# Three expert groups per attention step: new ring order, engine programs and load positions, fewer and larger lead-zeroing stores

A Trainium2 kernel in raw Bass, reviewed for correctness before it was run.

## The reference

~~~python
import numpy as np
import jax
import jax.numpy as jnp
def _softmax(x, axis=-1):
    return jax.nn.softmax(x, axis=axis)
def _gelu(x):
    return jax.nn.gelu(x, approximate=True)
def _silu(x):
    return jax.nn.silu(x)
def _sigmoid(x):
    return jax.nn.sigmoid(x)
def _layernorm(x, axis=-1, eps=1e-05):
    m = jnp.mean(x, axis=axis, keepdims=True)
    v = jnp.var(x, axis=axis, keepdims=True)
    return (x - m) / jnp.sqrt(v + eps)
def _scatter_add(tgt, idx, src, axis=0):
    return tgt.at[idx].add(src)
def _segment_sum(src, seg, n):
    return jax.ops.segment_sum(src, seg, n)
kernel_name = 'mk_adaln_d1_jaxref_r8_4af303'
def setup_inputs(seed: int=0):
    np.random.seed(seed)
    _w = jnp.asarray
    def _L0_attn_setup():
        import jax, jax.numpy as jnp
        import numpy as np
        D = 128
        H = 16
        HD = D // H
        EPS = 1e-06
        def _rmsnorm(x, w):
            xf = x.astype(jnp.float32)
            var = jnp.mean(xf * xf, axis=-1, keepdims=True)
            return (w * (xf * jax.lax.rsqrt(var + EPS))).astype(x.dtype)
        key = jax.random.key(seed)
        ks = jax.random.split(key, 10)
        B, N = (2, 256)
        s = 0.02
        return {'x': jax.random.normal(ks[0], (B, N, D), jnp.float32), 'Wq': jax.random.normal(ks[1], (D, D + H), jnp.float32) * s, 'bq': jnp.zeros((D + H,), jnp.float32), 'Wk': jax.random.normal(ks[2], (D, D), jnp.float32) * s, 'bk': jnp.zeros((D,), jnp.float32), 'Wv': jax.random.normal(ks[3], (D, D), jnp.float32) * s, 'bv': jnp.zeros((D,), jnp.float32), 'Wo': jax.random.normal(ks[4], (D, D), jnp.float32) * s, 'bo': jnp.zeros((D,), jnp.float32), 'qn_w': jnp.ones((HD,), jnp.float32), 'kn_w': jnp.ones((HD,), jnp.float32)}
    _L0_attn_in = _L0_attn_setup()
    def _L0_ffn_setup():
        import jax, jax.numpy as jnp
        import numpy as np
        TOP_K = 2
        key = jax.random.key(seed)
        k1, k2, k3 = jax.random.split(key, 3)
        B, S, H, E, D = (4, 128, 128, 32, 128)
        x = jax.random.normal(k1, (B, S, H), dtype=jnp.float32)
        router_w = jax.random.normal(k2, (E, H), dtype=jnp.float32) * (1.0 / np.sqrt(H))
        bound = float(np.sqrt(6.0 / ((1.0 + 0.01 ** 2) * H)))
        expert_weights = jax.random.uniform(k3, (E, H, D), dtype=jnp.float32, minval=-bound, maxval=bound)
        return {'x': x, 'router_w': router_w, 'expert_weights': expert_weights}
    _L0_ffn_in = _L0_ffn_setup()
    _L0_c = _w((lambda *s: np.random.randn(*s).astype(np.float32) * 0.05)(32, 128))
    _L0_wmod = _w((lambda *s: np.random.randn(*s).astype(np.float32) * 0.05)(128, 6 * 128) * 128 ** (-0.5))
    _d = {'L0_attn_x': _L0_attn_in['x'], 'L0_attn_Wq': _L0_attn_in['Wq'], 'L0_attn_bq': _L0_attn_in['bq'], 'L0_attn_Wk': _L0_attn_in['Wk'], 'L0_attn_bk': _L0_attn_in['bk'], 'L0_attn_Wv': _L0_attn_in['Wv'], 'L0_attn_bv': _L0_attn_in['bv'], 'L0_attn_Wo': _L0_attn_in['Wo'], 'L0_attn_bo': _L0_attn_in['bo'], 'L0_attn_qn_w': _L0_attn_in['qn_w'], 'L0_attn_kn_w': _L0_attn_in['kn_w'], 'L0_ffn_router_w': _L0_ffn_in['router_w'], 'L0_ffn_expert_weights': _L0_ffn_in['expert_weights'], 'L0_c': _L0_c, 'L0_wmod': _L0_wmod}
    _x0 = _d['L0_attn_x']
    _d['L0_attn_x'] = jax.random.normal(jax.random.fold_in(jax.random.key(seed), 1), (32, 256, 128), dtype=_x0.dtype)
    del _x0
    return _d
def reference(L0_attn_x, L0_attn_Wq, L0_attn_bq, L0_attn_Wk, L0_attn_bk, L0_attn_Wv, L0_attn_bv, L0_attn_Wo, L0_attn_bo, L0_attn_qn_w, L0_attn_kn_w, L0_ffn_router_w, L0_ffn_expert_weights, L0_c, L0_wmod):
    def _L0_attn_ref(x, Wq, bq, Wk, bk, Wv, bv, Wo, bo, qn_w, kn_w):
        import jax, jax.numpy as jnp
        import numpy as np
        D = 128
        H = 16
        HD = D // H
        EPS = 1e-06
        def _rmsnorm(x, w):
            xf = x.astype(jnp.float32)
            var = jnp.mean(xf * xf, axis=-1, keepdims=True)
            return (w * (xf * jax.lax.rsqrt(var + EPS))).astype(x.dtype)
        B, N, _ = x.shape
        qg = x @ Wq + bq
        Q, gate = (qg[..., :D], qg[..., D:])
        K = x @ Wk + bk
        V = x @ Wv + bv
        Q = Q.reshape(B, N, H, HD).transpose(0, 2, 1, 3)
        K = K.reshape(B, N, H, HD).transpose(0, 2, 1, 3)
        V = V.reshape(B, N, H, HD).transpose(0, 2, 1, 3)
        Q = _rmsnorm(Q, qn_w)
        K = _rmsnorm(K, kn_w)
        scores = jnp.einsum('bhqd,bhkd->bhqk', Q, K) / jnp.sqrt(jnp.float32(HD))
        attn = jax.nn.softmax(scores.astype(jnp.float32), axis=-1).astype(Q.dtype)
        out = jnp.einsum('bhqk,bhkd->bhqd', attn, V)
        out = out.transpose(0, 2, 1, 3)
        out = out * jax.nn.sigmoid(gate)[..., None]
        out = out.reshape(B, N, D)
        return out @ Wo + bo
    def _L0_ffn_ref(x, router_w, expert_weights):
        import jax, jax.numpy as jnp
        import numpy as np
        TOP_K = 2
        B, S, H = x.shape
        E = router_w.shape[0]
        T = B * S
        logits = jnp.einsum('bsh,eh->bse', x, router_w)
        rw = jax.nn.softmax(logits, axis=-1).reshape(T, E)
        x_flat = x.reshape(T, H)
        vals, idx = jax.lax.top_k(rw, TOP_K)
        w_masked = jnp.zeros_like(rw).at[jnp.arange(T)[:, None], idx].set(vals)
        def body(acc, we):
            w_e, W_e = we
            return (acc + x_flat * w_e[:, None] @ W_e, None)
        out_flat, _ = jax.lax.scan(body, jnp.zeros((T, H), dtype=x.dtype), (w_masked.T, expert_weights))
        return out_flat.reshape(B, S, H)
    x = L0_attn_x
    mod = (_silu(L0_c) @ L0_wmod).reshape(L0_c.shape[0], 6, 1, -1)
    sa, ca, ga, sb, cb, gb = (mod[:, 0], mod[:, 1], mod[:, 2], mod[:, 3], mod[:, 4], mod[:, 5])
    ga = (2 * (ga >= 0) - 1) * jnp.maximum(jnp.abs(ga), 0.25)
    gb = (2 * (gb >= 0) - 1) * jnp.maximum(jnp.abs(gb), 0.25)
    h = _layernorm(x, axis=-1) * (1 + ca) + sa
    x = x + ga * _L0_attn_ref(h, L0_attn_Wq, L0_attn_bq, L0_attn_Wk, L0_attn_bk, L0_attn_Wv, L0_attn_bv, L0_attn_Wo, L0_attn_bo, L0_attn_qn_w, L0_attn_kn_w)
    h = _layernorm(x, axis=-1) * (1 + cb) + sb
    x = x + gb * _L0_ffn_ref(h, L0_ffn_router_w, L0_ffn_expert_weights)
    return x
_drawn_inputs = setup_inputs
def setup_inputs(seed=0):
    import zlib
    import numpy as np
    out = dict(_drawn_inputs(seed))
    spreads = {'L0_attn_bq': (0.0, 0.8),
     'L0_attn_bk': (0.0, 2.0),
     'L0_attn_bv': (0.0, 0.8),
     'L0_attn_bo': (0.0, 0.3),
     'L0_attn_qn_w': (1.0, 0.6),
     'L0_attn_kn_w': (1.0, 0.6)}
    factors = {'L0_attn_Wq': 8.0, 'L0_attn_Wk': 8.0, 'L0_attn_Wv': 8.0, 'L0_attn_Wo': 8.0}
    for name, (base, spread) in spreads.items():
        noise = np.random.default_rng([zlib.crc32(name.encode()), seed]).standard_normal(out[name].shape)
        drawn = base * np.exp(spread * noise) if base else spread * noise
        out[name] = jnp.asarray(drawn.astype(out[name].dtype))
    for name, factor in factors.items():
        out[name] = (out[name] * factor).astype(out[name].dtype)
    return out
~~~

## The kernel before

This version passed the check below.

Parts that the change does not touch are left out, as marked.

~~~python
import numpy as np
import concourse.bass as bass
import concourse.mybir as mybir
F32 = mybir.dt.float32
BF16 = mybir.dt.bfloat16
I32 = mybir.dt.int32
U32 = mybir.dt.uint32
ALU = mybir.AluOpType
ACT = mybir.ActivationFunctionType
AX = mybir.AxisListType
P = 128
NB, NT = 32, 256
TB = NT // P
H, HD = 16, 8
E, TOPK = 32, 2
TOK = NB * NT
QKVG = 3 * P + H
TERMS = (3, 2, 1)
ROWS = HD * sum(TERMS)
MROW = P - 2
GROUPS = H // 4
VW = 32
CUTS = (0, 6, 12, 18, 25, 32)
SETS = 3
UR = P
UG = 4
PS, PD = 2, 2
XB = 4
YB = 4
FB = 4
MIX = 2 * TB + 1
REGION = UR + NT * max(hi - lo for lo, hi in zip(CUTS, CUTS[1:]))
ROWS_E = E * REGION
TABLE_STEPS = 10
LEADS = 8
HEADS = TB * 2 * H
MEANS = HEADS + 2 * TB
IOTAS = 9 + 2 * (len(CUTS) - 1)
class Chunk:
    def __init__(self, c):
        self.c, self.par, self.set = c, c % 2, c % SETS
        self.lo, self.hi = CUTS[c], CUTS[c + 1]
        self.least = TOPK * (self.hi - self.lo) * NT // UR
        most = (TOPK * (self.hi - self.lo) * NT + E * (UR - 1)) // UR
        self.groups = -(-most // UG)
        self.units = self.groups * UG
        self.start = self.hi + 8
        assert self.units <= P and self.units - self.least <= E
CHUNKS = [Chunk(c) for c in range(len(CUTS) - 1)]
def chunk_of(n):
    return next(k for k in CHUNKS if k.lo <= n < k.hi)
LN_EPS, RMS_EPS = 1e-5, 1e-6
MEAN_SCALE = (LN_EPS / RMS_EPS / HD) ** 0.5
W_SCALE = (LN_EPS / RMS_EPS) ** 0.5
SCALE = float(HD) ** -0.5
PR = 8
DEPTH = 9
LAG = 5
DRAIN = NB + 3
INNER, LAST = CHUNKS[:-1], CHUNKS[-1]
STEPS = NB + DEPTH - 1
def schedule():
    groups, g, free, behind = {}, 0, 0, []
    for k in INNER:
        k.base, at, local = g, max(k.start, free), 0
        while local < k.groups and at < DRAIN + 3:
            n = min(PS if at < DRAIN else PD, k.groups - local)
            groups[at] = (k, [(g + i, local + i) for i in range(n)])
            g, local, at = g + n, local + n, at + 1
        assert k is INNER[-1] or local == k.groups
        behind += [(k, g + i, local + i) for i in range(k.groups - local)]
        g += k.groups - local
        k.end = free = at if local == k.groups else STEPS
    LAST.base = g
    behind += [(LAST, g + i, i) for i in range(LAST.groups)]
    combined, n = {}, 0
    for s in range(STEPS):
        if n < LAST.lo and s > chunk_of(n).end:
            combined[s] = n
            n += 1
    return groups, combined, behind
GROUPS_IN, COMBINED_IN, BEHIND = schedule()
COMBINED = len(COMBINED_IN)
def groups_of(s):
    return GROUPS_IN[s][1] if s in GROUPS_IN else []
def groups_until(g, i):
    return (g - i + XB - 1) // XB
def combined_in(s):
    return COMBINED_IN.get(s)
def ring_order():
    order = []
    def heads(n, hs):
        if 0 <= n < NB:
            order.extend(("head", n, h) for h in hs)
    for s in range(DRAIN):
        g = [group for group, _ in groups_of(s)]
        heads(s - 3, [3])
        if len(groups_of(s - 1)) > 1:
            order.append(("out", groups_of(s - 1)[1][0]))
        heads(s - 3, range(4, 8))
        order.extend(("in", x) for x in g[:1])
        heads(s - 3, range(8, 13))
        order.extend(("out", x) for x in g[:1])
        heads(s - 3, [13, 14])
        order.extend(("in", x) for x in g[1:])
        heads(s - 3, [15])
        heads(s - 2, range(3))
    return order
RING = ring_order()
PLACE = {item: i for i, item in enumerate(RING)}
RINGS = 3
G_DRAIN = sum(len(groups_of(q)) for q in range(DRAIN))
def shared(g):
    return g >= G_DRAIN
BANK = {"hT": 0, "qkv0": 1, "qkv1": 0, "qkT": 0, "mT": 1, "o20": 1, "o21": 0, "onT": 0, "wo": 0, "h2T": 1, "lg": 0, "rank": 1, "tab": 1}
GA, GABO, SB, CB, GB, MODS = range(6)
def build(nc, x, Wq, bq, Wk, bk, Wv, bv, Wo, bo, qn_w, kn_w, router_w, expert_w, c_in, wmod, out):
    from contextlib import ExitStack
    ctx = ExitStack()
    def sb(name, shape, dt=F32):
        return ctx.enter_context(nc.sbuf_tensor(name, shape, dt))
    def ps(name, shape, dt=F32):
        return ctx.enter_context(nc.psum_tensor(name, shape, dt))
    def sem(name):
        return ctx.enter_context(nc.semaphore(name))
    def dram(name, shape, dt=F32):
        return nc.dram_tensor(name, shape, dt, kind="Internal").ap()
    with ctx:
# ... lines 129 to 132 left out
        x1_d = dram("x1_d", (NB, NT, P))
        xs_d = [dram(f"xs_d{i}", (ROWS_E, P)) for i in range(SETS)]
        ys_d = [dram(f"ys_d{k.c}", (k.units * UR, P)) for k in CHUNKS]
        ident = sb("ident", [P, P])
# ... lines 137 to 140 left out
        iota_p = sb("iota_p", [P, 1])
        pad_row = sb("pad_row", [P, len(CHUNKS)])
        past_pad = sb("past_pad", [P, len(CHUNKS)])
        iota_c = sb("iota_c", [P, E])
        unit0 = sb("unit0", [P, E])
        eps = sb("eps", [P, 2])
        zeros = sb("zeros", [P, LEADS * P])
        wqkv = sb("wqkv", [P, QKVG])
        bqkv = sb("bqkv", [NB, QKVG])
# ... lines 150 to 236 left out
        NPAIR = NB * TOPK * TB
        CH = TOPK * TB * max(k.hi - k.lo for k in CHUNKS)
# ... lines 239 to 254 left out
        def in_bank(g):
            return ring[PLACE["in", g] % RINGS if ("in", g) in PLACE else g % RINGS]
        def out_bank(g):
            return ring[PLACE["out", g] % RINGS] if ("out", g) in PLACE else out_ring[g % RINGS]
        loads, w_ld = sem("loads"), sem("w_ld")
        c_ld, wm_ld = sem("c_ld"), sem("wm_ld")
# ... lines 261 to 300 left out
        tab_ps, table_d = (sem(n) for n in ("tab_ps", "table_d"))
        lead_st = [sem(f"lead_st{i}") for i in range(SETS)]
        xt_ld = [sem(f"xt_ld{i}") for i in range(XB)]
        xsT_ps, xsT_d, ye_ps, ye_d = sem("xsT_ps"), sem("xsT_d"), sem("ye_ps"), sem("ye_d")
        yt_st = [sem(f"yt_st{i}") for i in range(YB)]
        look = sem("look")
# ... lines 307 to 310 left out
        def score_bank(b, h):
            return PLACE["head", b.n, h] % RINGS
        def wait(eng, s, n):
            if isinstance(n, int) and n <= 0:
                return
            eng.wait_ge(s, n)
# ... lines 317 to 319 left out
        def steps():
            def batch(n):
                return Batch(n, n % 2, n // 2) if 0 <= n < NB else None
            for s in range(NB + DEPTH - 1):
                yield s, batch(s + 1), *(batch(s - k) for k in range(DEPTH))
        def norm_stage(ahead, b0, b4):
            lo = 0 if b0 is not None else HEADS if ahead is not None else HEADS + TB
            hi = HEADS + TB if b4 is None else MEANS
            return (ahead.n if ahead is not None else b4.n + LAG), slice(lo, hi)
        def of_norms(task):
            def call(ahead, b0, b4):
                if ahead is not None or b4 is not None:
                    task(*norm_stage(ahead, b0, b4), ahead, b0, b4)
            return call
        def of_batch(task):
            def call(b, *which):
                if b is not None:
                    task(b, *which)
            return call
        def past_first(task, b):
            if b is not None and not (isinstance(b.n, int) and b.n == 0):
                task(b)
        def run(step):
            for s, *batches in steps():
                step(s, *batches)
        lead_stores = [9] + [8] * (SETS - 1)
        def unit_values(engine, chunk, lo, n, most):
            return nc.values_load_multi_w_load_instructions(
                table[0:1, chunk.par, lo:lo + n], engines=[engine], min_val=0, max_val=most,
                skip_runtime_bounds_check_because="the table holds rows and columns of whole units only")[1]
        block = ctx.enter_context(nc.Block())
        @block.sync
        def _(sp):
            sp.dma_start(c_sb[:], c_in).then_inc(c_ld, 16)
            sp.dma_start(wm[:], wmod).then_inc(wm_ld, 16)
            sp.dma_start(x_p[:, 0], x[0].rearrange("(p t) f -> p t f", t=TB)).then_inc(xp_ld[0], 16)
            for dst, src in (
                (wqkv[:, 0:P], Wq[:, 0:P]), (wqkv[:, P:2 * P], Wk),
                (bqkv[:, 0:P], bq[0:P].partition_broadcast(NB)), (bqkv[:, P:2 * P], bk.partition_broadcast(NB)),
            ):
                sp.dma_start(dst, src).then_inc(w_ld, 16)
            def load_x(dst, s, b):
                sp.dma_start(dst, x[b].rearrange("(p t) f -> p t f", t=TB) if isinstance(b, int)
                             else x[bass.ds(b, 1)].rearrange("o (p t) f -> (o p) t f", t=TB)).then_inc(s, 16)
            def mod_rows(dst, s, b, lo, n):
                row = mod_d[b, lo * P:(lo + n) * P] if isinstance(b, int) else \
                    mod_d[bass.ds(b, 1), lo * P:(lo + n) * P].rearrange("o f -> (o f)")
                sp.dma_start(dst, row.partition_broadcast(P)).then_inc(s, 16)
            @of_batch
# ... lines 369 to 372 left out
            def load_bias(b):
                if isinstance(b.n, int) and b.n == 0:
                    sp.wait_ge(bias_st, 16)
                wait(sp, qkv_d, TB * (b.n - 1))
                row = bias_d[b.n] if isinstance(b.n, int) else bias_d[bass.ds(b.n, 1)].rearrange("o f -> (o f)")
                sp.dma_start(bias_p[:, b.par], row.partition_broadcast(P)).then_inc(bp_ld[b.par], 16)
            @of_batch
            def load_x_out(b):
                if isinstance(b.n, int) and b.n == 0:
                    sp.wait_ge(mod_st, 16)
                wait(sp, h2_d, b.n - 1)
# ... lines 384 to 386 left out
            def store_x1(b):
                wait(sp, x1_done, b.n + 1)
                dst = x1_d[b.n] if isinstance(b.n, int) else x1_d[bass.ds(b.n, 1)].rearrange("o t f -> (o t) f")
                sp.dma_start(dst.rearrange("(p t) f -> p t f", t=TB), x1[:, b.par]).then_inc(x1_st[b.par], 16)
            @of_batch
# ... lines 392 to 403 left out
            @of_batch
            def load_heads(b, j):
                if isinstance(b.n, int) and b.n == 0:
                    sp.wait_ge(gp_const, IOTAS + 8)
                    if j == 0:
# ... lines 409 to 424 left out
                wait(sp, mrows_d, b.n + 1)
                sp.dma_start(q_aug[b.par][MROW:MROW + 2], mrows[:]).then_inc(mrow_ld, 16)
            def rows_complete(chunk):
                for i in range(2):
                    sp.wait_ge(scat[i], 16 * TOPK * TB * ((chunk.hi + 1 - i) // 2))
                sp.wait_ge(lead_st[chunk.set], 16 * lead_stores[chunk.set])
                sp.wait_ge(table_d, chunk.c + 1)
            def load_group(chunk, g, local):
                if local == 0:
                    rows_complete(chunk)
                wait(sp, xsT_ps, g - (XB - 1))
                n = UG // 2 if shared(g) else UG
                rows = unit_values(mybir.EngineType.SP, chunk, local * UG, n, ROWS_E - UR)
                for k in range(n):
                    sp.dma_start(xs_sb[:, g % XB, k, :], xs_d[chunk.set][bass.ds(rows[k], UR), :]).then_inc(xt_ld[g % XB], 16)
            def load_groups(s):
                for g, local in groups_of(s):
                    load_group(GROUPS_IN[s][0], g, local)
                if DRAIN + 3 <= s < STEPS:
                    for chunk, g, local in BEHIND[2 * (s - DRAIN - 3):2 * (s - DRAIN - 2)]:
                        load_group(chunk, g, local)
            def final_loads(b):
                sp.wait_ge(x1_st[b % 2], 16 * (b // 2 + 1))
                wait(sp, of_d, b - (FB - 1))
                sp.dma_start(x1_f[:, b % FB], x1_d[b].rearrange("(p t) f -> p t f", t=TB)).then_inc(f_ld[b % FB], 16)
                mod_rows(gb_f[:, b % FB], f_ld[b % FB], b, GB, 1)
            def final_store(b):
                sp.wait_ge(of_d, b + 1)
                sp.dma_start(out[b].rearrange("(p t) f -> p t f", t=TB), of[:, b % FB]).then_inc(out_st[b % FB], 16)
            def step(s, ahead, b0, b1, b2, b3, b4, b5, b6, b7, b8):
                load_bias(b0)
                load_x_norm(ahead)
                load_heads(b2, 1)
                load_x_out(b4)
                load_groups(s + 1)
                store_parts(b1)
                if combined_in(s - 2) is not None:
                    final_store(combined_in(s - 2))
                if combined_in(s) is not None:
                    final_loads(combined_in(s))
                load_heads(b1, 0)
                load_max_rows(b2)
                store_x1(b4)
            run(step)
            stored = sum(at < STEPS - 2 for at in COMBINED_IN)
            loaded = COMBINED
            for i in range(XB, len(BEHIND)):
                load_group(*BEHIND[i])
                if i % 2 == 1 and loaded < stored + FB:
                    final_loads(loaded)
                    loaded += 1
                elif i % 2 == 1:
                    final_store(stored)
                    final_loads(loaded)
                    stored, loaded = stored + 1, loaded + 1
            for n in range(stored, NB):
                while loaded < min(n + FB, NB):
                    final_loads(loaded)
# ... lines 483 to 487 left out
        def _(gp):
# ... lines 489 to 521 left out
            def scale_wqkv(b):
                if isinstance(b.n, int) and b.n == 0:
                    gp.wait_ge(w_ld, 16 * 8)
                    gp.wait_ge(caT_d, 1)
                wait(gp, qkv_ps, TB * (b.n - 1))
                gp.nop(nofuse=True)
                nc.gpsimd.tensor_tensor(wq_b[:, b.par], wqkv[:], caT[:, bass.ds(b.n, 1)].broadcast_to([P, QKVG]),
                                        ALU.mult).then_inc(wqb_d, 1)
                if isinstance(b.n, int) and b.n == 0:
                    for i in range(2):
                        nc.gpsimd.memset(q_aug[i][:], 0.0).then_inc(gp_const, 1)
# ... lines 533 to 633 left out
            def scatter(b, k):
                chunk = chunk_of(b.n)
                if chunk.c >= SETS and b.n == chunk.lo and k == 0:
                    gp.wait_ge(xsT_ps, CHUNKS[chunk.c - SETS].base + CHUNKS[chunk.c - SETS].groups)
                wait(gp, slot_d, b.n + 1)
                gp.nop(nofuse=True)
                nc.gpsimd.indirect_dma_start(xs_d[chunk.set], bass.IndirectOffsetOnAxis(ap=slot[:, b.par, k:k + 1], axis=0),
                                             h2[:, b.par, k % TB, :], None).then_inc(scat[b.par], 16)
            def gather(n, ks):
                chunk = chunk_of(n)
                if n == chunk.lo and ks[0] == 0:
                    gp.wait_ge(look, 4 * (chunk.c + 1))
                    for i in range(YB):
# ... lines 647 to 655 left out
            def gather_in(s, *ks):
                if combined_in(s) is not None:
                    gather(combined_in(s), ks)
            def attention_step(s, ahead, b0, b1, b2, b3, b4, b5, b6, b7, b8):
                scatter(b7, 3)
                copy_v(b2)
                gather_in(s, 0, 1)
                x_plus_bias(b4)
                scale_wo(b4)
                low_part(b1)
                keep_slot(b7)
                scale_wqkv(b0)
# ... lines 668 to 683 left out
                norm_qk(b0, 1)
            def drain_step(s, ahead, b0, b1, b2, b3, b4, b5, b6, b7, b8):
                if s == DRAIN:
                    scatter(b7, 3)
                gather_in(s, 0, 1)
# ... lines 689 to 691 left out
            def step(s, *batches):
                if s < DRAIN:
                    attention_step(s, *batches)
                else:
                    drain_step(s, *batches)
            run(step)
# ... lines 698 to 707 left out
        def _(act):
# ... lines 709 to 722 left out
            act.wait_ge(dve_const, 2)
            def zero_leads(i, e, n):
                leads = xs_d[i].rearrange("(e r) f -> e r f", r=REGION)[e:e + n, 0:UR, :]
                act.dma_start(leads.rearrange("e (p k) f -> p e (k f)", p=P),
                              zeros[:].rearrange("p (e c) -> p e c", e=LEADS)[:, 0:n, :]).then_inc(lead_st[i], 16)
            def normalise(src, lo, dst, dst_d):
                for t in range(TB):
                    ins = nc.scalar.activation(dst[:, t], src[:, t], ACT.Identity, scale=rstd[:, HEADS + lo + t:HEADS + lo + t + 1],
                                               bias=shift[:, lo + t:lo + t + 1])
                ins.then_inc(dst_d, 1)
            @of_norms
# ... lines 734 to 765 left out
            act.wait_ge(rwT_ps, 1)
            nc.scalar.activation(rwT[:], misc[0][:, 0:E], ACT.Copy).then_inc(rwT_done, 1)
            h1_transposed(Batch(0, 0, 0))
            act.wait_ge(mod_sb, 2)
            act.dma_start(mod_d, mod[:]).then_inc(mod_st, 16)
            act.dma_start(we[:].rearrange("k (e n) -> k e n", e=E), expert_w.rearrange("e k n -> k e n")).then_inc(we_ld, 16)
            act.wait_ge(dve_const, 4)
            zero_leads(0, 0, LEADS)
            @of_batch
            def gate_exp(b):
                wait(act, qkv_d, TB * (b.n + 1))
                wait(act, den_d, TB * (b.n - 1))
                nc.scalar.activation(eg[:, b.par], qkvg[:, b.par, :, 3 * P:QKVG], ACT.Exp, scale=-1.0).then_inc(eg_d, 1)
                if b.n < 8:
                    zero_leads(0, LEADS + 3 * b.n, 3)
                elif b.n < 8 * SETS:
                    zero_leads(b.n // 8, 4 * (b.n % 8), 4)
            @of_batch
            def high_part(b):
                wait(act, qkT_ps, b.n + 1)
                wait(act, parts_st, 64 * b.n)
                for k in range(2):
                    nc.scalar.activation(parts[:, k, 0], misc[BANK["qkT"]][:, k * NT:(k + 1) * NT], ACT.Copy,
                                         scale=w_col[:, k:k + 1]).then_inc(hi_d, 1)
            @of_batch
            def middle_part(b):
                wait(act, rest_d, b.n + 1)
                wait(act, parts_st, 64 * b.n)
                nc.scalar.activation(parts[:, :, 1], rest[:], ACT.Copy).then_inc(mid_d, 1)
            @of_batch
            def max_rows(b):
                wait(act, mT_ps, b.n + 1)
# ... lines 798 to 830 left out
            def rows_in(g):
                act.wait_ge(xsT_ps, g + 1)
                wait(act, ye_ps, g - (XB - 1))
                nc.scalar.activation(xsT[g % XB][:], in_bank(g), ACT.Copy).then_inc(xsT_d, 1)
            def load_half(chunk, g, local):
                if local == 0:
                    for i in range(2):
                        act.wait_ge(scat[i], 16 * TOPK * TB * ((chunk.hi + 1 - i) // 2))
                    act.wait_ge(lead_st[chunk.set], 16 * lead_stores[chunk.set])
                    act.wait_ge(table_d, chunk.c + 1)
                wait(act, xsT_ps, g - (XB - 1))
                rows = unit_values(mybir.EngineType.Activation, chunk, local * UG + UG // 2, UG // 2, ROWS_E - UR)
                for k in range(UG // 2):
                    act.dma_start(xs_sb[:, g % XB, UG // 2 + k, :],
                                  xs_d[chunk.set][bass.ds(rows[k], UR), :]).then_inc(xt_ld[g % XB], 16)
            def load_behind(g):
                places = [(GROUPS_IN[q][0], *group) for q in sorted(GROUPS_IN) for group in groups_of(q)] + BEHIND
                if shared(g + XB) and g + XB < len(places):
                    load_half(*places[g + XB])
            def rows_back(g):
                act.wait_ge(ye_ps, g + 1)
                wait(act, yt_st[g % YB], 16 * (g // YB))
                nc.scalar.activation(ys_sb[:, g % YB].rearrange("p k f -> p (k f)"), out_bank(g), ACT.Copy).then_inc(ye_d, 1)
            def store_group(chunk, g, local):
                act.wait_ge(ye_d, g + 1)
                act.dma_start(ys_d[chunk.c][local * UG * UR:(local + 1) * UG * UR, :].rearrange("(u p) f -> p u f", p=P),
                              ys_sb[:, g % YB]).then_inc(yt_st[g % YB], 16)
            def group_in(s, i):
                if i < len(groups_of(s)):
                    rows_in(groups_of(s)[i][0])
                    load_behind(groups_of(s)[i][0])
            def group_back(s, i):
                if i < len(groups_of(s)):
                    rows_back(groups_of(s)[i][0])
            def group_stored(s, i):
                if i < len(groups_of(s)):
                    store_group(GROUPS_IN[s][0], *groups_of(s)[i])
            def attention_step(s, ahead, b0, b1, b2, b3, b4, b5, b6, b7, b8):
                exp_head(b3, 2)
                exp_head(b3, 3)
                high_part(b1)
                group_back(s - 1, 1)
                exp_head(b3, 4)
                exp_head(b3, 5)
                group_stored(s - 1, 1)
                middle_part(b1)
                exp_head(b3, 6)
                exp_head(b3, 7)
                out_transposed(b3, 0)
                past_first(ln1_normalise, b0)
                group_in(s, 0)
                ln2_normalise(b5)
                exp_head(b3, 8)
                gate_exp(b2)
                exp_head(b3, 9)
                on_transposed(b4)
                exp_head(b3, 10)
                past_first(h1_transposed, b0)
                out_transposed(b3, 1)
                exp_head(b3, 11)
                exp_head(b3, 12)
                group_back(s, 0)
                exp_head(b3, 13)
                exp_head(b3, 14)
                group_stored(s, 0)
                group_in(s, 1)
                max_rows(b2)
                squares(b0)
                exp_head(b3, 15)
                out_transposed(b3, 2)
                norms_log(ahead, b0, b4)
                h2_transposed(b5)
                norms_seed(ahead, b0, b4)
                router_exp(b7)
                out_transposed(b3, 3)
                exp_head(b2, 0)
                exp_head(b2, 1)
            def drain_step(s, ahead, b0, b1, b2, b3, b4, b5, b6, b7, b8):
                if s == DRAIN:
                    group_back(s - 1, 1)
                    group_stored(s - 1, 1)
                ln2_normalise(b5)
                group_in(s, 0)
                on_transposed(b4)
                group_in(s, 1)
                h2_transposed(b5)
                router_exp(b7)
                group_back(s, 0)
                norms_log(ahead, b0, b4)
                norms_seed(ahead, b0, b4)
                group_back(s, 1)
                group_stored(s, 0)
                group_stored(s, 1)
            def step(s, *batches):
                if s < DRAIN:
                    attention_step(s, *batches)
                else:
                    drain_step(s, *batches)
            run(step)
            rows_in(BEHIND[0][1])
            load_behind(BEHIND[0][1])
            for i, (chunk, g, local) in enumerate(BEHIND):
                if i + 1 < len(BEHIND):
                    rows_in(g + 1)
                    load_behind(g + 1)
                rows_back(g)
                store_group(chunk, g, local)
        @block.vector
        def _(dve):
# ... lines 940 to 960 left out
            def norms_aggregate(k, part, ahead, b0, b4):
                wait(dve, st_d, k + 1)
                dve.nop(nofuse=True)
                for t in range(TB if ahead is None else 0, TB if b4 is None else 2 * TB):
                    ins = v.bn_aggr(mv[:, :, HEADS + t], st[:, t])
                ins.then_inc(mv_d, 1)
# ... lines 967 to 985 left out
            def norms_shift(k, part, ahead, b0, b4):
                lo, hi = (TB if ahead is None else 0), (TB if b4 is None else 2 * TB)
                wait(dve, rstd_d, k + 1)
                v.scalar_tensor_tensor(shift[:, lo:hi], mv[:, 0, HEADS + lo:HEADS + hi], -1.0, rstd[:, HEADS + lo:HEADS + hi],
                                       ALU.mult, ALU.mult).then_inc(shift_d, 1)
            first = Batch(0, 0, 0)
# ... lines 992 to 1136 left out
            def unit_table(chunk, k):
# ... lines 1138 to 1140 left out
                if k == 0:
                    dve.wait_ge(gp_const, IOTAS)
                    dve.wait_ge(carry_d, chunk.hi)
                wait(dve, tab, TABLE_STEPS * chunk.c + k)
                if k == 0:
# ... lines 1146 to 1174 left out
            def look_up(chunk, k):
                n = TOPK * TB * (chunk.hi - chunk.lo)
                pairs = slice(TOPK * TB * chunk.lo, TOPK * TB * chunk.hi)
                if k == 0:
                    dve.wait_ge(slota_d, chunk.hi)
                    dve.wait_ge(idxa_d, chunk.hi)
                wait(dve, look, 4 * chunk.c + k)
                if k == 0:
# ... lines 1183 to 1195 left out
            def combine(b):
# ... lines 1197 to 1212 left out
                v.tensor_tensor(of[:, i], yb[:], x1_f[:, i], ALU.add).then_inc(of_d, 1)
            def attention_step(s, ahead, b0, b1, b2, b3, b4, b5, b6, b7, b8):
                max_head(b2, 4)
                top_logits(b6)
# ... lines 1217 to 1330 left out
            def keep_slot(b):
                wait(dve, slot_d, b.n + 1)
                dve.wait_ge(slota_d, b.n)
                v.tensor_copy(slot_all[:, bass.ts(b.n, TOPK * TB)], slot[:, b.par]).then_inc(slota_d, 1)
            def drain_step(s, ahead, b0, b1, b2, b3, b4, b5, b6, b7, b8):
                if s == DRAIN:
                    keep_slot(b7)
# ... lines 1338 to 1375 left out
            def step(s, *batches):
                if s < DRAIN:
                    attention_step(s, *batches)
                else:
                    drain_step(s, *batches)
            run(step)
            first = sum(at < STEPS - 1 for at in COMBINED_IN)
            for b in range(first, NB):
                combine(b)
# ... lines 1385 to 1387 left out
        def _(pe):
# ... lines 1389 to 1458 left out
            def wait_ring(*item):
                if PLACE[item] >= RINGS:
                    kind, *last = RING[PLACE[item] - RINGS]
                    if kind == "head":
                        pe.wait_ge(exp_d, H * last[0] + last[1] + 1)
                    elif kind == "in":
                        pe.wait_ge(xsT_d, last[0] + 1)
                    else:
                        pe.wait_ge(ye_d, last[0] + 1)
            @of_batch
            def scores_k(b, h):
                if isinstance(b.n, int) and b.n == 0 and h == 0:
                    pe.wait_ge(ones_ld, 32)
                if h == 0:
                    wait(pe, mrow_ld, 16 * (b.n + 1))
                wait_ring("head", b.n, h)
                if isinstance(b.n, int) and b.n == 0 and h == 0:
                    pe.wait_ge(bias_sb, 1)
                pe.nop(nofuse=True)
# ... lines 1478 to 1541 left out
            def table_turned(s):
                for chunk in CHUNKS:
                    if s == chunk.hi + 6:
                        pe.wait_ge(tab, TABLE_STEPS * (chunk.c + 1))
                        bank = take("tab", chunk)
                        for k in range(2):
                            last = t_.matmul(bank[0:1, k * P:(k + 1) * P], ucol[:, k:k + 1], ident[:], start=True, stop=True)
                        last.then_inc(tab_ps, 1)
            def rows_turned(g):
                pe.wait_ge(xt_ld[g % XB], 16 * UG * (g // XB + 1))
                if g < G_DRAIN:
                    wait_ring("in", g)
                else:
                    pe.wait_ge(exp_d, H * NB)
                    pe.wait_ge(xsT_d, max(g - RINGS + 1, G_DRAIN))
                    pe.wait_ge(ye_d, G_DRAIN - 1)
                pe.nop(nofuse=True)
                for k in range(UG):
                    last = t_.transpose(in_bank(g)[:, k * P:(k + 1) * P], xs_sb[:, g % XB, k, :], ident[:])
                last.then_inc(xsT_ps, 1)
            def rows_times_expert(chunk, g, local):
                columns = unit_values(mybir.EngineType.PE, chunk, P + local * UG, UG, (E - 1) * P)
                pe.wait_ge(xsT_d, g + 1)
                if ("out", g) in PLACE:
                    wait_ring("out", g)
                else:
                    pe.wait_ge(mx_d, H * NB)
                    pe.wait_ge(oT_d, GROUPS * NB)
                    wait(pe, ye_d, g - RINGS + 1)
                pe.nop(nofuse=True)
                for k in range(UG):
                    last = t_.matmul(out_bank(g)[:, k * P:(k + 1) * P], xsT[g % XB][:, k * P:(k + 1) * P],
                                     we[:, bass.ds(columns[k], P)], start=True, stop=True)
                last.then_inc(ye_ps, 1)
            def expert_rows(s, i):
                if i < len(groups_of(s)):
                    if s == INNER[0].start and i == 0:
                        pe.wait_ge(we_ld, 16)
                    rows_turned(groups_of(s)[i][0])
            def expert_out(s, i):
                if i < len(groups_of(s)):
                    pe.wait_ge(table_d, GROUPS_IN[s][0].c + 1)
                    rows_times_expert(GROUPS_IN[s][0], *groups_of(s)[i])
            def attention_step(s, ahead, b0, b1, b2, b3, b4, b5, b6, b7, b8):
                scores_k(b3, 3)
                scores_q(b2, 5)
                transpose_qk(b1)
                expert_out(s - 1, 1)
                scores_q(b2, 6)
                scores_k(b3, 4)
                scores_k(b3, 5)
                scores_k(b3, 6)
                scores_q(b2, 7)
                probs_v(b3, 0)
                scores_q(b2, 8)
                scores_k(b3, 7)
                transpose_out(b4, 1)
                scores_q(b2, 9)
                scores_q(b2, 10)
                expert_rows(s, 0)
                scores_k(b3, 8)
                scores_k(b3, 9)
                scores_k(b3, 10)
                scores_q(b2, 11)
                probs_v(b3, 1)
                scores_q(b2, 12)
                transpose_on(b4)
                count_before(b6)
                scores_q(b2, 13)
                scores_k(b3, 11)
                past_first(transpose_h1, b0)
                scores_q(b2, 14)
                scores_k(b3, 12)
                scores_q(b2, 15)
                expert_out(s, 0)
                project_out(b4)
                scores_k(b3, 13)
                project(b0, 0)
                scores_k(b3, 14)
                expert_rows(s, 1)
                project(b0, 1)
                transpose_max(b2)
                scores_k(b3, 15)
                probs_v(b3, 2)
                scores_q(b1, 0)
                transpose_h2(b5)
                scores_q(b1, 1)
                probs_v(b3, 3)
                scores_q(b1, 2)
                scores_q(b1, 3)
                scores_k(b2, 0)
                logits(b5)
                scores_k(b2, 1)
                scores_k(b2, 2)
                table_turned(s)
                scores_q(b1, 4)
                transpose_out(b3, 0)
            def drain_step(s, ahead, b0, b1, b2, b3, b4, b5, b6, b7, b8):
                if s == DRAIN:
                    expert_out(s - 1, 1)
                table_turned(s)
                transpose_out(b4, 1)
                expert_rows(s, 0)
                transpose_on(b4)
                count_before(b6)
                expert_rows(s, 1)
                transpose_h2(b5)
                project_out(b4)
                expert_out(s, 0)
                logits(b5)
                expert_out(s, 1)
            def step(s, *batches):
                if s < DRAIN:
                    attention_step(s, *batches)
                else:
                    drain_step(s, *batches)
            run(step)
            pe.wait_ge(table_d, LAST.c + 1)
            rows_turned(BEHIND[0][1])
            for i, (chunk, g, local) in enumerate(BEHIND):
                if i + 1 < len(BEHIND):
                    rows_turned(g + 1)
                rows_times_expert(chunk, g, local)
_INS = ['L0_attn_x', 'L0_attn_Wq', 'L0_attn_bq', 'L0_attn_Wk', 'L0_attn_bk', 'L0_attn_Wv', 'L0_attn_bv', 'L0_attn_Wo',
        'L0_attn_bo', 'L0_attn_qn_w', 'L0_attn_kn_w', 'L0_ffn_router_w', 'L0_ffn_expert_weights', 'L0_c', 'L0_wmod']
def kernel(**inputs):
# ... lines 1668 to 1671 left out
    for name in _INS:
        a = np.ascontiguousarray(inputs[name])
        arrays[f"in_{name}"] = a
        args.append(nc.dram_tensor(f"in_{name}", a.shape, mybir.dt.from_np(a.dtype), kind="ExternalInput").ap())
    args.append(nc.dram_tensor("out_x", (NB, NT, P), F32, kind="ExternalOutput").ap())
# ... lines 1677 to 1680 left out
~~~

## The change

The change raises the expert groups handled in each attention step from two to three (`PS, PD = 3, 2`), so that more expert work hides under attention and less is left behind the drain. The ring order of heads, "in" and "out" items is respread, and the PE, ACT and SP programs are re-interleaved to match. The lead rows of sets 1 and 2 are zeroed with four stores of eight experts instead of eight stores of four, so the zeroing finishes earlier.

~~~diff
--- before.py
+++ after.py
@@ -23,9 +23,9 @@
 CUTS = (0, 6, 12, 18, 25, 32)
 SETS = 3
 UR = P
 UG = 4
-PS, PD = 2, 2
+PS, PD = 3, 2
 XB = 4
 YB = 4
 FB = 4
 MIX = 2 * TB + 1
@@ -94,16 +94,19 @@
             order.extend(("head", n, h) for h in hs)
     for s in range(DRAIN):
         g = [group for group, _ in groups_of(s)]
         heads(s - 3, [3])
-        if len(groups_of(s - 1)) > 1:
-            order.append(("out", groups_of(s - 1)[1][0]))
-        heads(s - 3, range(4, 8))
+        order.extend(("out", group) for group, _ in groups_of(s - 1)[2:])
+        heads(s - 3, range(4, 7))
         order.extend(("in", x) for x in g[:1])
-        heads(s - 3, range(8, 13))
+        heads(s - 3, [7, 8])
         order.extend(("out", x) for x in g[:1])
+        heads(s - 3, [9, 10])
+        order.extend(("in", x) for x in g[1:2])
+        heads(s - 3, [11, 12])
+        order.extend(("out", x) for x in g[1:2])
         heads(s - 3, [13, 14])
-        order.extend(("in", x) for x in g[1:])
+        order.extend(("in", x) for x in g[2:])
         heads(s - 3, [15])
         heads(s - 2, range(3))
     return order
 RING = ring_order()
@@ -341,9 +344,9 @@
                 task(b)
         def run(step):
             for s, *batches in steps():
                 step(s, *batches)
-        lead_stores = [9] + [8] * (SETS - 1)
+        lead_stores = [9] + [4] * (SETS - 1)
         def unit_values(engine, chunk, lo, n, most):
             return nc.values_load_multi_w_load_instructions(
                 table[0:1, chunk.par, lo:lo + n], engines=[engine], min_val=0, max_val=most,
                 skip_runtime_bounds_check_because="the table holds rows and columns of whole units only")[1]
@@ -436,12 +439,12 @@
                 n = UG // 2 if shared(g) else UG
                 rows = unit_values(mybir.EngineType.SP, chunk, local * UG, n, ROWS_E - UR)
                 for k in range(n):
                     sp.dma_start(xs_sb[:, g % XB, k, :], xs_d[chunk.set][bass.ds(rows[k], UR), :]).then_inc(xt_ld[g % XB], 16)
-            def load_groups(s):
-                for g, local in groups_of(s):
+            def load_groups(s, lo, hi):
+                for g, local in groups_of(s)[lo:hi]:
                     load_group(GROUPS_IN[s][0], g, local)
-                if DRAIN + 3 <= s < STEPS:
+                if DRAIN + 3 <= s < STEPS and lo == 0:
                     for chunk, g, local in BEHIND[2 * (s - DRAIN - 3):2 * (s - DRAIN - 2)]:
                         load_group(chunk, g, local)
             def final_loads(b):
                 sp.wait_ge(x1_st[b % 2], 16 * (b // 2 + 1))
@@ -455,16 +458,18 @@
                 load_bias(b0)
                 load_x_norm(ahead)
                 load_heads(b2, 1)
                 load_x_out(b4)
-                load_groups(s + 1)
+                load_groups(s + 1, 0, 1)
                 store_parts(b1)
+                load_groups(s + 1, 1, 2)
+                load_heads(b1, 0)
                 if combined_in(s - 2) is not None:
                     final_store(combined_in(s - 2))
                 if combined_in(s) is not None:
                     final_loads(combined_in(s))
-                load_heads(b1, 0)
                 load_max_rows(b2)
+                load_groups(s + 1, 2, PS)
                 store_x1(b4)
             run(step)
             stored = sum(at < STEPS - 2 for at in COMBINED_IN)
             loaded = COMBINED
@@ -777,10 +782,10 @@
                 wait(act, den_d, TB * (b.n - 1))
                 nc.scalar.activation(eg[:, b.par], qkvg[:, b.par, :, 3 * P:QKVG], ACT.Exp, scale=-1.0).then_inc(eg_d, 1)
                 if b.n < 8:
                     zero_leads(0, LEADS + 3 * b.n, 3)
-                elif b.n < 8 * SETS:
-                    zero_leads(b.n // 8, 4 * (b.n % 8), 4)
+                elif b.n < 8 + 4 * (SETS - 1):
+                    zero_leads(b.n // 4 - 1, LEADS * (b.n % 4), LEADS)
             @of_batch
             def high_part(b):
                 wait(act, qkT_ps, b.n + 1)
                 wait(act, parts_st, 64 * b.n)
@@ -868,33 +873,36 @@
             def attention_step(s, ahead, b0, b1, b2, b3, b4, b5, b6, b7, b8):
                 exp_head(b3, 2)
                 exp_head(b3, 3)
                 high_part(b1)
-                group_back(s - 1, 1)
+                group_back(s - 1, 2)
                 exp_head(b3, 4)
                 exp_head(b3, 5)
-                group_stored(s - 1, 1)
+                group_stored(s - 1, 2)
                 middle_part(b1)
                 exp_head(b3, 6)
+                group_in(s, 0)
                 exp_head(b3, 7)
                 out_transposed(b3, 0)
                 past_first(ln1_normalise, b0)
-                group_in(s, 0)
                 ln2_normalise(b5)
                 exp_head(b3, 8)
+                group_back(s, 0)
                 gate_exp(b2)
                 exp_head(b3, 9)
                 on_transposed(b4)
                 exp_head(b3, 10)
+                group_stored(s, 0)
+                group_in(s, 1)
                 past_first(h1_transposed, b0)
                 out_transposed(b3, 1)
                 exp_head(b3, 11)
                 exp_head(b3, 12)
-                group_back(s, 0)
+                group_back(s, 1)
                 exp_head(b3, 13)
                 exp_head(b3, 14)
-                group_stored(s, 0)
-                group_in(s, 1)
+                group_stored(s, 1)
+                group_in(s, 2)
                 max_rows(b2)
                 squares(b0)
                 exp_head(b3, 15)
                 out_transposed(b3, 2)
@@ -906,10 +914,10 @@
                 exp_head(b2, 0)
                 exp_head(b2, 1)
             def drain_step(s, ahead, b0, b1, b2, b3, b4, b5, b6, b7, b8):
                 if s == DRAIN:
-                    group_back(s - 1, 1)
-                    group_stored(s - 1, 1)
+                    group_back(s - 1, 2)
+                    group_stored(s - 1, 2)
                 ln2_normalise(b5)
                 group_in(s, 0)
                 on_transposed(b4)
                 group_in(s, 1)
@@ -1553,9 +1561,9 @@
                     wait_ring("in", g)
                 else:
                     pe.wait_ge(exp_d, H * NB)
                     pe.wait_ge(xsT_d, max(g - RINGS + 1, G_DRAIN))
-                    pe.wait_ge(ye_d, G_DRAIN - 1)
+                    pe.wait_ge(ye_d, G_DRAIN if ("out", G_DRAIN - 1) in PLACE else G_DRAIN - 1)
                 pe.nop(nofuse=True)
                 for k in range(UG):
                     last = t_.transpose(in_bank(g)[:, k * P:(k + 1) * P], xs_sb[:, g % XB, k, :], ident[:])
                 last.then_inc(xsT_ps, 1)
@@ -1585,24 +1593,26 @@
             def attention_step(s, ahead, b0, b1, b2, b3, b4, b5, b6, b7, b8):
                 scores_k(b3, 3)
                 scores_q(b2, 5)
                 transpose_qk(b1)
-                expert_out(s - 1, 1)
+                expert_out(s - 1, 2)
                 scores_q(b2, 6)
                 scores_k(b3, 4)
                 scores_k(b3, 5)
                 scores_k(b3, 6)
                 scores_q(b2, 7)
+                expert_rows(s, 0)
                 probs_v(b3, 0)
                 scores_q(b2, 8)
                 scores_k(b3, 7)
                 transpose_out(b4, 1)
                 scores_q(b2, 9)
+                scores_k(b3, 8)
                 scores_q(b2, 10)
-                expert_rows(s, 0)
-                scores_k(b3, 8)
+                expert_out(s, 0)
                 scores_k(b3, 9)
                 scores_k(b3, 10)
+                expert_rows(s, 1)
                 scores_q(b2, 11)
                 probs_v(b3, 1)
                 scores_q(b2, 12)
                 transpose_on(b4)
@@ -1612,14 +1622,14 @@
                 past_first(transpose_h1, b0)
                 scores_q(b2, 14)
                 scores_k(b3, 12)
                 scores_q(b2, 15)
-                expert_out(s, 0)
+                expert_out(s, 1)
                 project_out(b4)
                 scores_k(b3, 13)
                 project(b0, 0)
                 scores_k(b3, 14)
-                expert_rows(s, 1)
+                expert_rows(s, 2)
                 project(b0, 1)
                 transpose_max(b2)
                 scores_k(b3, 15)
                 probs_v(b3, 2)
@@ -1637,9 +1647,9 @@
                 scores_q(b1, 4)
                 transpose_out(b3, 0)
             def drain_step(s, ahead, b0, b1, b2, b3, b4, b5, b6, b7, b8):
                 if s == DRAIN:
-                    expert_out(s - 1, 1)
+                    expert_out(s - 1, 2)
                 table_turned(s)
                 transpose_out(b4, 1)
                 expert_rows(s, 0)
                 transpose_on(b4)
~~~

## The check

The check is the build for the chip, then a run in the instruction-level simulator with its race detector on. The run must end, and the outputs must be finite and agree with the reference within bounds. The ways it can end:

A. it passes
B. a data race: two accesses to the same memory (SBUF, PSUM or DRAM) that nothing orders, a PSUM bank conflict among them
C. a semaphore race: a wait that different increments can meet, or an increment or clear that is not ordered with a wait and can change what the wait sees
D. deadlock or hang: instructions wait on each other for ever, whether the build finds the cycle, the simulator stops, or the run times out
E. NaN or inf turns up in an output or on the way
F. wrong values: finite, but they differ from the reference by more than the check allows
G. a read of memory that was never written or still holds another tile's data, or an access out of bounds
H. the build refuses the kernel: no space, an operand or instruction that the hardware rules do not allow, or a check of the builder such as low-precision accumulation
I. the chip stops the program with an error

## The review, before the run

**Schedule, worked out.** Chunks 0 to 2 have 14 groups each and chunks 3 and 4 have 15.
- With `PS = 3`, chunk 0 runs in steps 14–18, chunk 1 in 20–24 and chunk 2 in 26–30.
- Chunk 3 runs three groups in each of steps 33 and 34, then two in each of 35–37. That is 12 groups, 42–53.
- `G_DRAIN` moves from 42 to 48, and `LAST.base` stays 57.
- `BEHIND` shrinks from 24 groups to 18: groups 54–56 of chunk 3, then 57–71 of LAST.
- `COMBINED` becomes 18, in steps 20–25, 26–31 and 32–37.

**Ring banks: safe.** RING per step is head 3, out(s-1)[2], 4–6, in0, 7–8, out0, 9–10, in1, 11–12, out1, 13–14, in2, 15, next 0–2. PE issues in exactly this order and ACT releases in the same order. `wait_ring` therefore always names the item three places back.

**Drain handover: safe.** `("out", 47)` is not in PLACE, so group 47 uses `out_ring` behind `mx_d`, `oT_d` and `ye_d >= 45`. Group 48 takes `ring[0]` after `exp_d >= H * NB`, `xsT_d >= 48` and `ye_d >= 47`, which together cover every earlier ring user.

**Buffers: safe.** Loading g waits for `xsT_ps >= g-3`. The three SP positions wait for the previous step's last group, then this step's groups 0 and 1, all reachable on PE. `xsT` and `ys_sb` keep four slots with unchanged waits.

**Lead zeroing: safe.** Batches 8–11 give set 1 and batches 12–15 give set 2, at experts 0, 8, 16 and 24. Four stores match `[4] * (SETS - 1)`, and `zeros` has room for eight.

**Chunk 3 on ACT: ordered.** Its first shared group is 48, local 6, so ACT skips the `local == 0` waits. PE waited for `table_d >= 4` before `expert_rows(33, 1)`, and ACT's `rows_in(44)` waits on later PE work. Scatter completion reaches ACT through SP, `xt_ld` and PE.

**Least trusted place: `load_behind` in the drain.** It loads half of group g+4 right after `rows_in(g)`. Before the change, step 37 held groups 46 and 47, so ACT loaded 50 and 51, still chunk 3. Group 57 was fetched only after `run(step)`.

Now step 37 holds groups 52 and 53. `group_in(37, 1)` calls `load_behind(53)`, which is `load_half(LAST, 57, 0)`. Because `local == 0`, ACT blocks there on the scatters of batches up to 31 and on `act.wait_ge(table_d, chunk.c + 1)`, that is `table_d >= 5`.

LAST's table cannot exist yet. PE turns it at `s == chunk.hi + 6`, step 38. The visible ACT steps contain no table copy and GpSimd cannot read PSUM, so DVE must copy the row out in step 38 or 39.

While blocked, ACT has not reached `router_exp(b7)` of step 37 (batch 30), `group_back(37, *)`, or anything in step 38. PE gets through: `expert_out(37, 1)` needs `xsT_d >= 54` and `ye_d >= 51`, both already met.

DVE is the doubtful engine. The softmax of batch 30 needs ACT's exponentials, and `DEPTH = 9` implies a b8 stage. No visible step body uses b8, so it most plausibly turns those exponentials into weights at step 38. If DVE reaches that wait before it stores LAST's table, then DVE waits for ACT's `router_exp(30)` while ACT waits for DVE's `table_d`. A consumer at b7 in step 37 closes the cycle too. Only a table copy placed ahead of the weights inside step 38, with no other DVE wait for `router_exp(30)` ahead of it, escapes.

SP also meets `rows_complete(LAST)` early, at step 38 through `BEHIND[3]`. Nothing SP does after it there feeds the table, so that wait alone is harmless.

A smaller doubt is `look_up`, whose step is hidden. Gathers now begin at `hi + 14` instead of `hi + 16` to `hi + 18`. A late `look_up` would also hang.

Numerics, shapes and dtypes are untouched. The post-run SP loop counts (stored 18, loaded 18) keep `of_d` satisfiable.

Chances: A 16%, B 4%, C 2%, D 73%, E 1%, F 2%, G 1%, H 1%, I 0%.

Forecast: D

## The result

The version deadlocked.

~~~text
DeadlockException: Deadlock detected!
simulate(): machine quiescent with 5 timeline(s) still parked — deadlock:
  core 0 I-10292: parked on SemWait { wait: SyncWait { sync_type: semaphore, id: 211, ant_name: Some("table_d"), wait_mode: sem_ge_imm, wait_value: Some(5), wait_reg: None }, receive_overhead_ns: 4 }
  core 0 I-15166: parked on SemWait { wait: SyncWait { sync_type: semaphore, id: 194, ant_name: Some("elg_d"), wait_mode: sem_ge_imm, wait_value: Some(31), wait_reg: None }, receive_overhead_ns: 11 }
  core 0 I-25110: parked on SemWait { wait: SyncWait { sync_type: semaphore, id: 211, ant_name: Some("table_d"), wait_mode: sem_ge_imm, wait_value: Some(5), wait_reg: None }, receive_overhead_ns: 12 }
  core 0 I-2838: parked on SemWait { wait: SyncWait { sync_type: semaphore, id: 211, ant_name: Some("table_d"), wait_mode: sem_ge_imm, wait_value: Some(5), wait_reg: None }, receive_overhead_ns: 0 }
  core 0 I-6203: parked on SemWait { wait: SyncWait { sync_type: semaphore, id: 227, ant_name: Some("look"), wait_mode: sem_ge_imm, wait_value: Some(16), wait_reg: None }, receive_overhead_ns: 8 }
  Core 0: DVE waits for ACT, ACT waits for DVE.
  Core 0: DVE is stuck at I-15166 (EventSemaphore, just before kernel.py:1308): elg_d (Sem194) is 30 and must be >= 31. ACT I-10311 (Activation, kernel.py:835) would add 1, but comes 7 instructions after I-10292, where ACT is stuck; 1 more instruction would add to it.
  Core 0: ACT is stuck at I-10292 (EventSemaphore, just before kernel.py:350): table_d (Sem211) is 4 and must be >= 5. DVE I-15192 (TensorCopy, kernel.py:1182) would add 1, but comes 16 instructions after I-15166, where DVE is stuck.
  Core 0: PE is stuck at I-25110 (EventSemaphore, just before kernel.py:1568): table_d (Sem211) is 4 and must be >= 5. DVE I-15192 (TensorCopy, kernel.py:1182) would add 1, but comes 16 instructions after I-15166, where DVE is stuck.
  Core 0: PL is stuck at I-6203 (EventSemaphore, just after kernel.py:658): look (Sem227) is 13 and must be >= 16. DVE I-15176 (TensorTensor, kernel.py:1194) would add 1, but comes 7 instructions after I-15166, where DVE is stuck; 6 more instructions would add to it.
  Core 0: SP is stuck at I-2838 (EventSemaphore, just before kernel.py:350): table_d (Sem211) is 4 and must be >= 5. DVE I-15192 (TensorCopy, kernel.py:1182) would add 1, but comes 16 instructions after I-15166, where DVE is stuck.
~~~

## The repair

A later version passed the same check. Against the failing version:

~~~diff
--- before.py
+++ after.py
@@ -857,19 +857,20 @@
                 wait(act, yt_st[g % YB], 16 * (g // YB))
                 nc.scalar.activation(ys_sb[:, g % YB].rearrange("p k f -> p (k f)"), out_bank(g), ACT.Copy).then_inc(ye_d, 1)
             def store_group(chunk, g, local):
                 act.wait_ge(ye_d, g + 1)
                 act.dma_start(ys_d[chunk.c][local * UG * UR:(local + 1) * UG * UR, :].rearrange("(u p) f -> p u f", p=P),
                               ys_sb[:, g % YB]).then_inc(yt_st[g % YB], 16)
             def group_in(s, i):
                 if i < len(groups_of(s)):
                     rows_in(groups_of(s)[i][0])
-                    load_behind(groups_of(s)[i][0])
+                    if s < DRAIN:
+                        load_behind(groups_of(s)[i][0])
             def group_back(s, i):
                 if i < len(groups_of(s)):
                     rows_back(groups_of(s)[i][0])
             def group_stored(s, i):
                 if i < len(groups_of(s)):
                     store_group(GROUPS_IN[s][0], *groups_of(s)[i])
             def attention_step(s, ahead, b0, b1, b2, b3, b4, b5, b6, b7, b8):
                 exp_head(b3, 2)
                 exp_head(b3, 3)
@@ -923,18 +924,20 @@
                 group_in(s, 1)
                 h2_transposed(b5)
                 router_exp(b7)
                 group_back(s, 0)
                 norms_log(ahead, b0, b4)
                 norms_seed(ahead, b0, b4)
                 group_back(s, 1)
                 group_stored(s, 0)
                 group_stored(s, 1)
+                for g, _ in groups_of(s):
+                    load_behind(g)
             def step(s, *batches):
                 if s < DRAIN:
                     attention_step(s, *batches)
                 else:
                     drain_step(s, *batches)
             run(step)
             rows_in(BEHIND[0][1])
             load_behind(BEHIND[0][1])
             for i, (chunk, g, local) in enumerate(BEHIND):
~~~

## Which parts matter

Each of these was run through the same check:

- only the part of the repair at lines 866 to 866 (from `load_behind(groups_of(s)[i][0])`) of the failing version: deadlocked, as before
- only the part of the repair at lines 932 to 932 (from `def step(s, *batches):`) of the failing version: failed with a data race ("RaceCondition: Single-core race (core 0) / WRITE(xs_sb) without proper synchronization with prior op WRITE(xs_sb) that updates xt_ld0 to 848, but this WRITE only waited on xt_ld0 >= 832. Both are SDMA packets (numbered per (queue, engine) ring, over the whole run, in the order their producers registered them): prior is packets on HWDGE queue of Activation (qActDynamicHW) engines 0,1,2,3,4,5,6,7,8,9,10,11,12,13,14,15 (#85 on engine 0); current is packets on HWDGE queue of Activation (qActDynamicHW) engines 0,1,2,3,4,5,6,7,8,9,10,11,12,13,14,15 (#91 on eng")

## Why

**What the lines do.** `load_behind(g)` makes ACT load half of group g + `XB` = g + 4 once that group is `shared`. When that group is the first of its chunk, `load_half` takes its `if local == 0:` branch. There ACT waits for `act.wait_ge(table_d, chunk.c + 1)`. `group_in` calls `load_behind` directly after `rows_in`. In `drain_step`, `group_in(s, 1)` stands before `router_exp(b7)`.

**What the change moved.** With `PS = 2`, chunk 3 ran in steps 35 to 37 as groups 42 to 47. Step 37 therefore loaded groups 50 and 51, both of chunk 3. Group 57, the first of LAST, was loaded from group 53, after `run(step)`.

With `PS = 3`, chunk 3 starts in step 33 and runs groups 42–44, 45–47, 48–49, 50–51 and 52–53. `LAST.base` is still 57. `group_in(37, 1)` now calls `load_behind(53)`, which is `load_half(LAST, 57, 0)`, and LAST is chunk 4. ACT then waits for `table_d >= 5`.

**The cycle, in code order.**
- ACT: the `table_d >= 5` wait (I-10292) comes first. The increment of `elg_d` (I-10311) comes 7 instructions later. `elg_d` stands at 30 and must reach 31, which fits batch 30, and `b7` in step 37 is batch 30. The "1 more" increment fits batch 31 in step 38. The body at kernel.py:835 is left out, so reading it as `router_exp` is an inference from its place and count.
- DVE: the `elg_d >= 31` wait (I-15166) comes first. The copy that raises `table_d` to 5 (I-15192) comes 16 instructions later.

So ACT waits for DVE's table copy, and DVE waits for an ACT instruction that stands behind ACT's own wait.

PE, SP and GpSimd are victims. PE's only visible wait for `table_d >= 5` is the one after `run(step)`, so PE had by all signs already passed `table_turned(38)`. Only DVE's copy was missing. SP is in `rows_complete(LAST)`. GpSimd waits for `look >= 16`, whose increments also lie behind DVE's stop.

**The repair.** The guard `if s < DRAIN:` stops the early call. The loop at the end of `drain_step` makes the same call after `router_exp(b7)` and both `group_back` calls. In step 37 ACT now raises `elg_d` to 31 first. DVE goes on to the copy, and ACT's wait is met.

Neither part is enough alone:
- With the guard only, it still deadlocked. The message is not printed. By the code, halves of groups 52 to 57 are never loaded. Slot 0 then ends at 832 + 32 = 864, while `rows_turned(52)` waits for 16·4·14 = 896. That would be a different hang from the original one: a load that is never issued, not a cycle.
- With the loop only, the code calls `load_behind` twice for each group in the drain, so ACT's half is loaded again. The race fits group 52. Slot 0 stands at 832 after 13 groups of 64, and the first write of the second half takes it to 848. The repeated write had waited only for 832.

Together they passed, so this cures the order and does not merely quiet a checker. The cure is specific to this schedule. `load_behind(53)` still blocks ACT before step 38's `router_exp` of batch 31. It works because DVE reaches the copy without needing that batch. The pass shows this, but the DVE lines are left out.

The ring order, the `lead_stores` and `zero_leads` change, the SP positions and the `ye_d` adjustment are kept in the passing version and have no part in the cycle.

Not settled: in which DVE step the `elg_d` wait stands, and whether `PS = 3` alone on the old program would stop the same way (not run).

## On a chip

The program would hang on a chip too: each engine runs its own instruction stream, and here the ACT and DVE waits can never be satisfied, whatever the timing. This rests on the code, the tool's message and the Trainium skill's page on debugging hangs, which lists an unsatisfiable set of semaphore waits as a cause.

## The review in hindsight

The review was right, in letter and in mechanism. The deciding step was to renumber the groups under `PS = 3` and follow the prefetch distance: "`group_in(37, 1)` calls `load_behind(53)`, which is `load_half(LAST, 57, 0)`". It then asked what ACT had not yet issued at that wait and named batch 30's `router_exp(b7)`. It also found the engine that closes the loop, "DVE waits for ACT's `router_exp(30)` while ACT waits for DVE's `table_d`".

The DVE order could not be read from the visible lines. The review said so and named what an escape would need, a table copy placed ahead of the weights with no other DVE wait for `router_exp(30)` ahead of it. The run shows a DVE wait for `elg_d >= 31` ahead of the copy: I-15166 stands before I-15192. It also correctly treated SP's early `rows_complete(LAST)` as harmless to the cycle. Its lesser doubt, a late `look_up`, was not the cause: `look` stopped at 13 because DVE was already parked.

## What to carry to other kernels

When a change alters how many work items run per step, recompute which step each prefetch lands in, above all the prefetch that crosses into the next chunk and takes a first-of-chunk wait. For every wait that moves earlier in an in-order engine, list the increments that now stand behind it and check whether the producer of the awaited semaphore needs one of them. When such a call is moved, remove the old one and add the new one together: here the removal alone deadlocked and the addition alone wrote the same buffer twice in a race.
